# A change to a kernel

A Trainium2 kernel in raw Bass. Each change is traced through the code before it is run; then its result is given, and at the end why.

## The inputs

From the reference program:

~~~python
kernel_name = 'mk_adj_resnorm_d1_adj_r2_1de125'
_drawn_inputs = setup_inputs
def setup_inputs(seed: int=0):
    np.random.seed(seed)
    _w = jnp.asarray
    def _rec_inputs():
        import jax
        import jax.numpy as jnp
        _gk = jax.random.key(seed)
        x = -0.0005207 + 1.001 * jax.random.normal(jax.random.fold_in(_gk, 1), (2048, 256), jnp.float32)
        _a = jax.random.bernoulli(jax.random.fold_in(_gk, 2), 0.0078125, (2048, 2048))
        adj = _a.astype(jnp.int32)
        return (x, adj)
    x, adj = _rec_inputs()
    def _L0_gnn_setup():
        import jax, jax.numpy as jnp
        import numpy as np
        N = 2048
        STATE_DIM = 256
        OUTPUT_DIM = 256
        N_STEPS = 5
        W_STD = 0.02
        def _lin_params(key, out_dim, in_dim):
            W = jax.random.normal(key, (out_dim, in_dim), dtype=jnp.float32) * W_STD
            b = jnp.zeros((out_dim,), dtype=jnp.float32)
            return (W, b)
        key = jax.random.key(seed)
        ks = jax.random.split(key, 10)
        prop_state = jax.random.normal(ks[0], (N, STATE_DIM), dtype=jnp.float32)
        A = jax.random.randint(ks[1], (N, N), 0, 2, dtype=jnp.int64)
        in_W, in_b = _lin_params(ks[2], STATE_DIM, STATE_DIM)
        out_W, out_b = _lin_params(ks[3], STATE_DIM, STATE_DIM)
        r_W, r_b = _lin_params(ks[4], STATE_DIM, 3 * STATE_DIM)
        z_W, z_b = _lin_params(ks[5], STATE_DIM, 3 * STATE_DIM)
        h_W, h_b = _lin_params(ks[6], STATE_DIM, 3 * STATE_DIM)
        o1_W, o1_b = _lin_params(ks[7], STATE_DIM, STATE_DIM)
        o2_W, o2_b = _lin_params(ks[8], OUTPUT_DIM, STATE_DIM)
        return {'prop_state': prop_state, 'A': A, 'in_W': in_W, 'in_b': in_b, 'out_W': out_W, 'out_b': out_b, 'r_W': r_W, 'r_b': r_b, 'z_W': z_W, 'z_b': z_b, 'h_W': h_W, 'h_b': h_b, 'o1_W': o1_W, 'o1_b': o1_b, 'o2_W': o2_W, 'o2_b': o2_b}
    _L0_gnn_all = _L0_gnn_setup()
    _L0_gnn_in = {k: v for k, v in _L0_gnn_all.items() if k in ('in_W', 'in_b', 'out_W', 'out_b', 'r_W', 'r_b', 'z_W', 'z_b', 'h_W', 'h_b', 'o1_W', 'o1_b', 'o2_W', 'o2_b')}
    del _L0_gnn_all
    return {'x': x, 'adj': adj, 'L0_gnn_in_W': _L0_gnn_in['in_W'], 'L0_gnn_in_b': _L0_gnn_in['in_b'], 'L0_gnn_out_W': _L0_gnn_in['out_W'], 'L0_gnn_out_b': _L0_gnn_in['out_b'], 'L0_gnn_r_W': _L0_gnn_in['r_W'], 'L0_gnn_r_b': _L0_gnn_in['r_b'], 'L0_gnn_z_W': _L0_gnn_in['z_W'], 'L0_gnn_z_b': _L0_gnn_in['z_b'], 'L0_gnn_h_W': _L0_gnn_in['h_W'], 'L0_gnn_h_b': _L0_gnn_in['h_b'], 'L0_gnn_o1_W': _L0_gnn_in['o1_W'], 'L0_gnn_o1_b': _L0_gnn_in['o1_b'], 'L0_gnn_o2_W': _L0_gnn_in['o2_W'], 'L0_gnn_o2_b': _L0_gnn_in['o2_b']}
def setup_inputs(seed=0):
    import zlib
    import numpy as np
    out = dict(_drawn_inputs(seed))
    spreads = {'L0_gnn_in_b': (0.0, 0.1),
     'L0_gnn_out_b': (0.0, 0.1),
     'L0_gnn_r_b': (0.0, 0.8),
     'L0_gnn_z_b': (0.0, 0.8),
     'L0_gnn_h_b': (0.0, 0.797),
     'L0_gnn_o1_b': (0.0, 0.1),
     'L0_gnn_o2_b': (0.0, 0.1)}
    factors = {'L0_gnn_r_W': 8.0}
    for name, (base, spread) in spreads.items():
        noise = np.random.default_rng([zlib.crc32(name.encode()), seed]).standard_normal(out[name].shape)
        drawn = base * np.exp(spread * noise) if base else spread * noise
        out[name] = jnp.asarray(drawn.astype(out[name].dtype))
    for name, factor in factors.items():
        out[name] = (out[name] * factor).astype(out[name].dtype)
    return out
~~~

## The kernel

This version passes the check below. Parts that the changes do not touch are left out, as marked.

~~~python
import concourse.bass as bass
from concourse import mybir
from contextlib import ExitStack
F32 = mybir.dt.float32
F16 = mybir.dt.float16
F8 = mybir.dt.float8e4
I32 = mybir.dt.int32
U32 = mybir.dt.uint32
ACT = mybir.ActivationFunctionType
ALU = mybir.AluOpType
AX = mybir.AxisListType.X
RMAX = bass.bass_isa.ReduceOp.max
RADD = bass.bass_isa.ReduceOp.add
P = 128
N = 2048
D = 256
STEPS = 5
FT = D // P
JT = N // P
CW = 512
CH = N // CW
JC = CW // P
KT = 3 * FT
GD = 3 * D
GT = GD // P
# ... lines 26 to 28 left out
LAST = STEPS - 1
TOP = 2.0 ** 14
# ... lines 31 to 33 left out
LN_EPS = 1e-5
NEWTON = 3
PASSES = ((0, 0), (0, 1), (1, 0))
# ... lines 37 to 40 left out
Y_PLACE = {"y11": Y11, "y21": Y21, "y22": Y22, "t1": YT1, "t2": YT2, "t3": YT3, "t4": YT4}
PAIR_TILES = ((0, 0), (0, 1), (1, 1), (1, 0))
PAIR_ORDER = ((0, 1, 2, 3), (1, 2, 0, 3), (1, 2, 0, 3))
RS_ORDER = ("y11", "y22", "t12", "t3", "y21", "t4")
TURN_ORDER = {False: (0, 1, 2, 3), True: (0, 1, 3, 2)}
TJOBS = [(d, m) for d in range(2) for m in range(PAIRS)]
RING_A = 11
# ... lines 48 to 53 stand in the diff
    with ctx:
        def sb(name, shape, dt):
            return ctx.enter_context(nc.sbuf_tensor(name, shape, dt))
        def sem(name):
            return ctx.enter_context(nc.semaphore(name))
        def need(eng, s, value):
            if value > 0:
                eng.wait_ge(s, value)
# ... lines 62 to 86 left out
        state_t = sb("state_t", [P, FT, N], F32)
        sop_words = sb("sop_words", [P, NX * CW], F32)
        sop = sop_words[:, :].bitcast(F16).rearrange("p (o s n) -> p o s n", o=NX, s=2)
        split = sop_words[:, 0:4 * CW].bitcast(F16).rearrange("p (c s f n) -> p c s f n", c=2, s=2, f=FT)
        wss = sb("wss", [P, 4, 2, GD // 2], F16)
        w16 = sb("w16", [P, KT, 2, GD], F16)
        o16 = sb("o16", [P, FT, 2, 2 * D], F16)
# ... lines 94 to 98 left out
        hid = pq_words[:, 0:FT * CW].rearrange("p (k n) -> p k n", k=FT)
        hid16 = pq_words[:, FT * CW:slot_words].bitcast(F16).rearrange("p (k s n) -> p k s n", k=FT, s=2)
# ... lines 101 to 119 left out
        r_buf = tmp[:, 0:2 * CW].rearrange("p (f n) -> p f n", f=FT)
        z_buf = tmp[:, 2 * CW:4 * CW].rearrange("p (f n) -> p f n", f=FT)
        h_buf = tmp[:, 4 * CW:6 * CW].rearrange("p (f n) -> p f n", f=FT)
        rs16 = tmp[:, 6 * CW:8 * CW].bitcast(F16).rearrange("p (s f n) -> p s f n", s=2, f=FT)
# ... lines 124 to 136 left out
        bias_sb = sb("bias_sb", [P, 12], F32)
# ... lines 138 to 144 left out
        ln_mv = sb("ln_mv", [P, 2 * JC, 2], F32)
        ln_t = sb("ln_t", [P, 6, 2 * JC], F32)
        PX, SIG, PW, OMG, OMGP, UG, UO1, UO2, OM1, OM2, T0, T1, SIGX = [scal[:, i:i + 1] for i in range(13)]
        bank = [ctx.enter_context(nc.psum_tensor(f"bank{i}", [P, CW], F32)) for i in range(8)]
        bank_a, bank_b, bank_c, bank_e, bank_f = bank[0], bank[1], bank[2], bank[3], bank[7]
        gate_bank = bank[4:7]
# ... lines 151 to 186 left out
        s_c0, s_c1 = sem("s_c0"), sem("s_c1")
        s_act = sem("s_act")
        s_rs, s_rt, s_rsh, s_rsl = sem("s_rs"), sem("s_rt"), sem("s_rsh"), sem("s_rsl")
        s_keep, s_zh, s_new = sem("s_keep"), sem("s_zh"), sem("s_new")
        s_sph, s_spl = sem("s_sph"), sem("s_spl")
        s_ts, s_soph, s_sopl = sem("s_ts"), sem("s_soph"), sem("s_sopl")
        s_sfull, s_ssum, s_ssh, s_ssl = [sem(n) for n in ("s_sfull", "s_ssum", "s_ssh", "s_ssl")]
        s_turn = [[sem(f"s_turn{i}{b}") for b in range(2)] for i in range(3)]
        s_xs, s_xc, s_x22, s_xh, s_xl = sem("s_xs"), sem("s_xc"), sem("s_x22"), sem("s_xh"), sem("s_xl")
        s_o1, s_hid, s_hh, s_hl = sem("s_o1"), sem("s_hid"), sem("s_hh"), sem("s_hl")
# ... lines 197 to 202 stand in the diff
        def cols(c):
# ... lines 204 to 209 stand in the diff
            return g < 2 or t < LAST
        def y_order(t, g):
            if g == 0:
                return "y11", "y22", "t1", "t3", "t2", "y21", "t4"
# ... lines 214 to 231 left out
        def rs_before(n):
            t, c = n // CH, n % CH
            if t == 0:
                return FT * n
            pairs = 2 * (t - 1) + (1 if c >= 2 else 0)
            return FT * CH + len(RS_ORDER) * pairs + (FT * (c - 2) if t == LAST and c > 2 else 0)
# ... lines 238 to 247 left out
        def operand_block(xo, part, mm):
# ... lines 249 to 252 left out
            return 10 + 10 * part + 2 * (xo - XS1) + mm
        turn_blocks = (slice(0, 8), slice(8, 18), slice(18, 28))
# ... lines 255 to 262 left out
        def wait_turned(eng, f, n):
            for part in ((1, 2) if f else (0,)):
                for b in range(2):
                    need(eng, s_turn[part][b], 16 * turns(n, b))
# ... lines 267 to 276 stand in the diff
        def final_split_at(c):
            return CH + (0, 1, 4)[c]
        def turned(t, c):
            return {1: (c - 1, 0), 2: (c - 1, 1)} if t == 0 and c > 0 else {}
# ... lines 281 to 285 left out
        def store_rows(sp, c):
            for h in range(2):
                if c < 2 or (c == CH - 1 and h == 0):
                    sp.wait_ge(s_norm, JC * min(c, 2) + 2 * h + 2)
                else:
                    sp.wait_ge(s_norm_a, 2 * h + 2 if c == 2 else JC + 2)
# ... lines 292 to 295 left out
        def _(sp):
# ... lines 297 to 303 left out
            sp.dma_start(bias_sb[:, :], bias).then_inc(s_bias, 16)
# ... lines 305 to 316 left out
            for k in range(2 * JT):
# ... lines 318 to 323 left out
                if k in (11, 15, 19, 23):
                    f, part = (k - 11) // 8, (k - 11) // 4 % 2
                    ns = slice(part * N // 2, (part + 1) * N // 2)
                    sp.dma_start(state_t[:, f, ns], x_t[f * P:(f + 1) * P, ns]).then_inc(s_xt[f], 16)
# ... lines 328 to 391 left out
            for t in range(1, STEPS):
# ... lines 393 to 395 left out
                for at in range(4 * (t - 1) + 1, 4 * t + 1):
                    if at == 4 * LAST - 1:
                        sp.wait_ge(s_gate, GT * (CH * LAST + 2))
# ... lines 399 to 413 left out
        def _(pool):
# ... lines 415 to 441 left out
            pool.wait_ge(s_b2, 16)
            for c in range(CH):
                pool.wait_ge(s_xr[c % 2], 16 * (c // 2 + 1))
# ... lines 445 to 450 stand in the diff
                for k in range(FT):
                    act.wait_ge(s_fold, 3 * d + k + 1)
                    nc.scalar.copy(fold[:, FT * d + k, 0:CW], bank[FT * d + k][:, :])
                act.wait_ge(s_fold, 3 * d + 3)
                nc.scalar.copy(fold[:, FT * d:FT * d + FT, CW:GD],
                               bank[4 + d][:, :].rearrange("p (k m) -> p k m", k=FT)).then_inc(s_fev, 1)
            def cast_first_row():
                half_n = N // 2
                act.wait_ge(s_row0, 16)
                nc.scalar.activation(a8[:, 0, 0:half_n], stage[:, 0, 0:half_n], ACT.Copy,
                                     accum_out=mx[:, 5:6], saturate=False).then_inc(s_cast0, 1)
                act.wait_ge(s_adj[0], 16)
                nc.scalar.activation(a8[:, 0, half_n:], stage[:, 0, half_n:], ACT.Copy,
# ... lines 464 to 483 left out
            def split_hi(c, at, new, scale=SIGX):
# ... lines 485 to 490 left out
                if at == split_at(LAST, 2):
                    act.wait_ge(s_o1, FT)
                if at == split_at(LAST, 3):
                    act.wait_ge(s_o1, 2 * FT)
                nc.scalar.activation(split[:, c % 2, 0, :, :], state_t[:, :, cols(c)], ACT.Identity, scale=scale) \
                    .then_inc(s_sph, 1)
            def state_hi(t, p):
                act.wait_ge(s_new, FT * (CH * (t - 1) + 2 * p + 2))
                act.wait_ge(s_gate, GT * pair_at(t, p))
# ... lines 500 to 503 left out
                nc.scalar.activation(sop[:, YT1:, 0, :], state_sums_at, ACT.Identity, scale=SIGX).then_inc(s_soph, 1)
# ... lines 505 to 507 left out
            def rows_hi(n, f):
# ... lines 509 to 512 left out
                if f == 0:
                    act.wait_ge(s_new, state_done(at, 0))
# ... lines 515 to 519 left out
                    nc.scalar.activation(turn[:, 0:4 * P], new[:, 0, :], ACT.Identity, scale=SIGX).then_inc(s_xh, 1)
# ... lines 521 to 523 left out
            def rows_hi_x22(n):
                c = turn_chunk(n)
                act.wait_ge(s_new, state_done(n - n % CH + c, 1))
                nc.scalar.activation(turn_slots[turn_slot(n)][:, 8 * P:10 * P].rearrange("p (m n) -> p m n", m=2),
                                     state_t[:, 1, cols(c)].rearrange("p (m e n) -> p e m n", m=2, e=2)[:, 1],
                                     ACT.Identity, scale=SIGX).then_inc(s_x22, 1)
            def rows_hi_sums(n):
                act.wait_ge(s_xs, n + 1)
                act.wait_ge(s_x22, n + 1)
                nc.scalar.activation(turn_slots[turn_slot(n)][:, 10 * P:18 * P], row_sum_words(n), ACT.Identity,
                                     scale=SIGX).then_inc(s_xh, 1)
            def gate_act(n, gi):
                dst = (r_buf, z_buf, h_buf)[gi // FT]
                act.wait_ge(s_gate, GT * n + gi + 1)
                if gi < 2 * FT:
                    need(act, s_new, FT * n if n > CH and n % CH == 2 else FT * n + gi % FT - 1)
                nc.scalar.activation(dst[:, gi % FT, :], gate_bank[gi % 3][:, :],
                                     ACT.Tanh if gi >= 2 * FT else ACT.Sigmoid,
                                     bias=bias_sb[:, 4 + gi:5 + gi], scale=UG).then_inc(s_act, 1)
            def reset_hi(n, f):
                act.wait_ge(s_rs, FT * n + f + 1)
                nc.scalar.activation(rs16[:, 0, f, :], r_buf[:, f, :], ACT.Identity, scale=SIGX).then_inc(s_rsh, 1)
            def seed(n, c, gi):
                need(act, s_act, GT * n if n == CH * LAST + 2 and gi < 3 else GT * n + gi - 2)
                if n == CH * LAST + 2 and gi == 0:
                    act.wait_ge(s_hid, FT + 1)
                if n == CH * LAST + 2 and gi in (1, 2):
                    act.wait_ge(s_y, JC + (4 if gi == 1 else 2))
                nc.scalar.activation(gate_bank[gi % 3][:, :], deg[:, 0, cols(c)], ACT.Identity,
                                     scale=vdeg[:, 0, gi:gi + 1]).then_inc(s_c0, 1)
# ... lines 554 to 560 stand in the diff
                    elif c < CH - 1:
                        seed(n + 1, c + 1, gi - 3)
                    if gi < FT:
                        reset_hi(n, gi)
# ... lines 565 to 568 left out
                    if t < LAST and c == CH - 1 and gi == 4:
                        rows_hi(n, 0)
                    if n == 0 and gi == 2:
                        state_weight_hi()
                    if t == 0 and gi == 3 and c + 1 < CH:
                        split_hi(c + 1, split_at(t, c + 1), 0)
                    if t > 0 and c % 2 == 0 and gi == 2:
# ... lines 576 to 589 stand in the diff
                    nc.scalar.activation(hid[:, m, :], hidden_bank(c, m)[:, :], ACT.Tanh,
                                         bias=bias_sb[:, 10 + m:11 + m], scale=UO1).then_inc(s_hid, 1)
            def copy_p1(t, g):
                act.wait_ge(s_p1, 4 * (t - 1) + g + 1)
                need(act, s_yl, y_before(t, g))
                if g == 2:
                    act.wait_ge(s_new, FT * pair_at(t, 0) + 1)
                if g == 0 and t > 1:
                    act.wait_ge(s_new, FT * pair_at(t - 1, 1) + 1)
                nc.scalar.copy(sum_1, bank_a[:, :]).then_inc(s_sum1, 1)
            def y_hi(t, g, name):
# ... lines 601 to 621 left out
                act.wait_ge(s_gate, GT * (CH * t + (0 if g < 2 else 2)))
                if paired(t, g) and g % 2 and name == y_order(t, g)[0]:
                    act.wait_ge(s_sopl, 2 * pair_index(t, g // 2) + 2)
                nc.scalar.activation(y_dst(t, g, name)[:, 0, :], src, ACT.Copy, scale=PSC).then_inc(s_yh, 1)
# ... lines 626 to 628 left out
            def group(t, g):
# ... lines 630 to 651 left out
            def pair_seed(t, p, gate, s):
# ... lines 653 to 663 left out
                row, scale = pair_term(p, gate, s, 0)
# ... lines 665 to 675 left out
            def pair_act(t, p, gate, i):
# ... lines 677 to 684 left out
                nc.scalar.activation(h_pair[s] if gate == 2 else slot, slot, ACT.Tanh if gate == 2 else ACT.Sigmoid,
                                     bias=bias_sb[:, 4 + gi:5 + gi], scale=UG).then_inc(s_act, 1)
            def pair_reset_hi(t, p, name):
                n, sums = pair_at(t, p), 4 * pair_index(t, p)
                if name in ("y11", "y22", "y21"):
                    tile = {"y11": 0, "y22": 2, "y21": 3}[name]
                    act.wait_ge(s_rs, FT * n + tile + 1)
                    src, dst = r_pair[:, tile, :], rs_at[name][:, 0, :]
                elif name == "t12":
                    act.wait_ge(s_rt, sums + 3)
                    src, dst = rs_sums_12, rs_t12[:, :, 0, :]
                elif name == "t3":
                    act.wait_ge(s_rt, sums + 2)
                    src, dst = sum_v, rs_t3[:, 0, :]
                else:
                    act.wait_ge(s_rt, sums + 4)
                    src, dst = r_pair[:, 1, :], rs_at["t4"][:, 0, :]
# ... lines 702 to 741 left out
            for k in range(JT + 1, 2 * JT):
                cast_rows(k)
                if JT + 3 <= k < JT + 3 + CH:
                    c = k - JT - 3
                    act.wait_ge(s_dg, c + 1)
                    nc.scalar.copy(deg[:, 0, cols(c)], bank[p0_bank(1, 1)][:, :]).then_inc(s_deg_in, 1)
# ... lines 748 to 753 left out
            def degrees_even(c):
                act.wait_ge(s_dg, CH + c + 1)
                nc.scalar.copy(deg[:, 1, cols(c)], bank[4 + c][:, :]).then_inc(s_deg_even, 1)
# ... lines 757 to 771 left out
            for t in range(1, STEPS):
# ... lines 773 to 780 left out
                if t < LAST:
# ... lines 782 to 785 left out
                    group(t, 2)
                    state_hi(t, 1)
                    group(t, 3)
                    pair_gates(t, 1)
                else:
                    split_hi(0, final_split_at(0), CH * t + 2, SIG)
                    split_hi(1, final_split_at(1), CH * t + 2, SIG)
                    group(t, 2)
                    split_hi(2, split_at(t, 2), CH * t)
# ... lines 795 to 810 stand in the diff
            def link(ins):
                chain[0] += 1
                ins.then_inc(s_sc, 1)
                dve.wait_ge(s_sc, chain[0])
            for i, (lo, hi) in enumerate(X_PARTS):
                dve.wait_ge(s_x[i], 16)
                last = nc.vector.tensor_reduce(mx[:, 7 + i:8 + i], x_nat[:, lo:hi, :],
                                               mybir.AxisListType.XY, ALU.max, apply_absolute_value=True)
            link(last)
# ... lines 820 to 822 left out
            link(nc.vector.tensor_scalar(PX.bitcast(U32), T0.bitcast(U32), EXP_BITS, None, ALU.bitwise_and))
# ... lines 824 to 834 left out
            for d in range(2):
# ... lines 836 to 840 left out
                nc.vector.scalar_tensor_tensor(v_part[:, d, :], gw[:, FT * d + 1, :],
                                               bias_sb[:, FT * d + 1:FT * d + 2], v_part[:, d, :],
                                               ALU.mult, ALU.add).then_inc(s_vpart, 1)
# ... lines 844 to 856 left out
            def split_raw(done, dst, src, scale):
                nc.vector.tensor_scalar(dst[0], src, scale, None, ALU.mult).then_inc(s_wh, 1)
                dve.wait_ge(s_wh, done)
                nc.vector.scalar_tensor_tensor(dst[1], src, scale, dst[0], ALU.mult, ALU.subtract).then_inc(s_wl, 1)
# ... lines 861 to 894 left out
            def make_diag(d):
# ... lines 896 to 898 left out
                for j in range(JT):
                    last = nc.vector.tensor_scalar(diag[d][:, j, :], ident[:, :], degc[:, d, j:j + 1], None, ALU.mult)
# ... lines 901 to 905 left out
            for d in range(2):
                for m in range(GT):
                    part = v_part[:, d, feat(m)]
                    last = nc.vector.scalar_tensor_tensor(part, v_sum[:, d, feat(m)], 1.0, ident[:, :],
# ... lines 910 to 1010 left out
            def update(n, c, f):
                k = FT * n + f + 1
                dve.wait_ge(s_act, GT * n + 4 + f + 1)
                nc.vector.tensor_tensor(z_buf[:, f, :], z_buf[:, f, :], h_buf[:, f, :], ALU.mult).then_inc(s_zh, 1)
                dve.wait_ge(s_zh, k)
                dve.wait_ge(s_keep, k)
                nc.vector.tensor_tensor(state_t[:, f, cols(c)], z_buf[:, f, :], r_buf[:, f, :], ALU.subtract) \
                    .then_inc(s_new, 1)
            def gates(t, c):
# ... lines 1020 to 1056 left out
                if ahead:
                    degree_part(n + 1, (c + 1) % CH, 0)
                if t == 0 and c + 1 < CH:
                    split_lo(c + 1, split_at(t, c + 1))
# ... lines 1061 to 1071 stand in the diff
                    degree_part(n + 1, (c + 1) % CH, 1)
                if t == 0:
# ... lines 1074 to 1096 stand in the diff
                    dve.wait_ge(s_hid, k)
                    nc.vector.tensor_scalar(hid16[:, m, 0, :], hid[:, m, :], TOP, None, ALU.mult).then_inc(s_hh, 1)
                    dve.wait_ge(s_hh, k)
                    nc.vector.scalar_tensor_tensor(hid16[:, m, 1, :], hid[:, m, :], TOP, hid16[:, m, 0, :],
                                                   ALU.mult, ALU.subtract).then_inc(s_hl, 1)
            ln_chain = [0]
            def ln_link(ins):
                ln_chain[0] += 1
                ins.then_inc(s_ln, 1)
                dve.wait_ge(s_ln, ln_chain[0])
            def statistics(c, j):
                dve.wait_ge(s_y, JC * c + j + 1)
                return nc.vector.bn_stats(ln_st[:, (JC if c == CH - 1 else 0) + j, :], y[:, c % 2, j, :])
            def residual_rows(c, js):
                dve.wait_ge(s_xb, c + 1)
                for i, j in enumerate(js):
                    if c == CH - 1 or j % 2 == 0:
                        dve.wait_ge(s_o2, 2 * c + 1 + (j if c == CH - 1 else j // 2))
# ... lines 1115 to 1122 left out
            def add_rows(c, js):
                dve.wait_ge(s_xb, c + 1)
                for j in js:
                    dve.wait_ge(s_o2, 2 * c + 1 + (j if c == CH - 1 else j // 2))
                    rows = y[:, c % 2, j, :]
                    nc.vector.scalar_tensor_tensor(rows, head_rows(c, j), UO2, rows, ALU.mult, ALU.add) \
                        .then_inc(s_y, 1)
            def aggregate(js):
                for j in js:
                    last = nc.vector.bn_aggr(ln_mv[:, j, :], ln_st[:, j, :])
                ln_link(last)
            def inverse_root(n):
                var, a, b, r = [ln_t[:, i, 0:n] for i in range(4)]
                ln_link(nc.vector.tensor_scalar(var, ln_mv[:, 0:n, 1], LN_EPS, None, ALU.add))
                ln_link(nc.vector.tensor_scalar(a.bitcast(U32), var.bitcast(U32), 1, None, ALU.logical_shift_right))
                ln_link(nc.vector.tensor_scalar(r.bitcast(I32), a.bitcast(I32), -1.0, float(0x5F3759DF),
                                                ALU.mult, ALU.add))
                for _ in range(NEWTON):
                    ln_link(nc.vector.tensor_tensor(a, r, r, ALU.mult))
                    ln_link(nc.vector.scalar_tensor_tensor(b, a, -0.5, var, ALU.mult, ALU.mult))
                    ln_link(nc.vector.scalar_tensor_tensor(r, b, 1.5, r, ALU.add, ALU.mult))
            def variance(part):
                js = slice(part * JC, (part + 1) * JC)
                nc.vector.tensor_scalar(ln_t[:, 0, js], ln_mv[:, js, 1], LN_EPS, None, ALU.add).then_inc(s_var, 1)
            def inverse_root_by_act(part):
# ... lines 1148 to 1154 stand in the diff
                ln_link(nc.vector.scalar_tensor_tensor(r, b, 1.5, r, ALU.add, ALU.mult))
                nc.vector.scalar_tensor_tensor(mr, ln_mv[:, js, 0], -1.0, r, ALU.mult, ALU.mult).then_inc(s_rstd, 1)
            def normalize(c, at, js):
                for j in js:
                    nc.vector.tensor_scalar(y[:, c % 2, j, :], y[:, c % 2, j, :], ln_mv[:, at + j, 0:1],
                                            ln_t[:, 3, at + j:at + j + 1], ALU.subtract, ALU.mult).then_inc(s_norm, 1)
            def layer_norm(c):
                aggregate(range(JC))
                inverse_root(JC)
                normalize(c, 0, range(JC))
            def sums_u(t, g):
# ... lines 1166 to 1169 left out
                if g == 2:
                    dve.wait_ge(s_new, FT * pair_at(t, 0) + 4)
                if g == 0 and t > 1:
                    dve.wait_ge(s_new, FT * pair_at(t - 1, 1) + 4)
                nc.vector.tensor_tensor(sum_u, bank_b[:, :], sum_1, ALU.add).then_inc(s_sumu, 1)
            def sums_v(t, g):
# ... lines 1176 to 1178 left out
                nc.vector.tensor_tensor(sum_v, bank_e[:, :], sum_u, ALU.add).then_inc(s_u4, 1)
            def y_sum(t, g, name):
                at = 4 * (t - 1) + g
                if name == "y22":
                    dve.wait_ge(s_p7, at + 1)
                    dve.wait_ge(s_u4, at + 1)
                    nc.vector.tensor_tensor(sum_1, bank_f[:, :], sum_v, ALU.add).then_inc(s_y22, 1)
                elif name == "y12":
                    dve.wait_ge(s_p3, at + 1)
                    dve.wait_ge(s_y22, at + 1)
                    nc.vector.tensor_tensor(sum_v, bank_c[:, :], sum_v, ALU.add).then_inc(s_y12, 1)
                elif name == "y21":
                    dve.wait_ge(s_p4, at + 1)
                    dve.wait_ge(s_u4, at + 1)
                    nc.vector.tensor_tensor(sum_u, bank_f[:, :], sum_u, ALU.add).then_inc(s_y21, 1)
# ... lines 1194 to 1296 left out
            def group(t, g):
# ... lines 1298 to 1354 left out
            def pair_degree(t, p, gate, s):
                slot = pair_banks[gate][s][:, :]
                row, scale = pair_term(p, gate, s, 1)
# ... lines 1358 to 1484 left out
            for t in range(1, STEPS):
# ... lines 1486 to 1496 left out
                if t < LAST:
# ... lines 1498 to 1502 left out
                    group(t, 2)
                    state_sums(t, 1)
                    state_lo(t, 1)
                    group(t, 3)
                    pair_gates(t, 1)
                else:
                    split_lo(0, final_split_at(0), SIG)
                    split_lo(1, final_split_at(1), SIG)
                    group(t, 2)
                    split_lo(2, split_at(t, 2))
                    layer_norm(0)
                    group(t, 3)
# ... lines 1515 to 1529 stand in the diff
            ln_link(last)
            aggregate(range(JC, 2 * JC))
            variance(1)
            inverse_root_by_act(1)
            normalize(CH - 1, JC, range(JC // 2))
        @block.tensor
        def _(pe):
            for d in range(2):
                wide = [(bank[FT * d + k][:, :], k, 0, CW) for k in range(FT)]
                narrow = [(bank[4 + d][:, k * D:(k + 1) * D], k, CW, GD) for k in range(FT)]
                order = [(p, ct) for ct in range(FT) for p in wide] + [(p, ct) for p in narrow for ct in range(FT)]
                for (dst, k, lo, hi), ct in order:
                    pe.wait_ge(s_gwp[FT * d + ct], 32)
                    last = nc.tensor.matmul(dst, iow[:, FT * d + ct, feat(k)], gw[:, FT * d + ct, lo:hi],
                                            start=ct == 0, stop=ct == FT - 1)
                    if ct == FT - 1 and (lo == 0 or k == FT - 1):
                        last.then_inc(s_fold, 1)
# ... lines 1547 to 1565 left out
            for c in range(CH):
                for f in range(FT):
                    for j in range(JQ, JT):
                        for part in range(2):
                            last = adj_mm(bank[2 * c + f], a8, j, part, f, c)
                    last.then_inc(s_q0, 1)
# ... lines 1572 to 1600 left out
            for c in range(CH):
                for f in range(FT):
                    for j in range(JQ, JT):
                        for part in range(2):
                            last = adj_mm(bank[p0_bank(c, f)], at8, j, part, f, c)
# ... lines 1606 to 1612 left out
            def product(dst, at, xo, mo, pairs, first=True, final=True):
                pe.wait_ge(s_place[mo], 16 * (at + 1))
                for m in pairs:
                    for part in range(2):
                        last = nc.tensor.matmul(dst[:, :], xop[:, m // 2, operand_block(xo, part, m % 2), :],
# ... lines 1618 to 1620 left out
                                                skip_group_check=True)
                return last
            every = range(PAIRS)
            def group(t, g):
# ... lines 1625 to 1707 left out
            def gate_tile(t, c, gi):
                n = CH * t + c
                dst = gate_bank[gi % 3]
# ... lines 1711 to 1714 left out
                for i, k in enumerate(order):
# ... lines 1716 to 1721 left out
                    for wp, xp in PASSES:
# ... lines 1723 to 1728 left out
                        last = nc.tensor.matmul(dst[:, :], w16[:, k, wp, feat(gi)], rhs, start=False,
                                                stop=i == KT - 1 and (wp, xp) == PASSES[-1],
                                                skip_group_check=True)
                last.then_inc(s_gate, 1)
            def pair_product(t, p, gate, dst, name, weights, final=False):
# ... lines 1734 to 1741 left out
                for d in range(2):
# ... lines 1743 to 1746 left out
                    for wp, xp in PASSES:
                        last = nc.tensor.matmul(dst[:, :], weights(d, wp), yop[:, d, Y_PLACE[name], xp, :],
                                                start=False,
                                                stop=final and gate < 2 and d == 1 and (wp, xp) == PASSES[-1],
                                                skip_group_check=True)
                if gate == 2:
                    half_name = "t12" if name in ("t1", "t2") else name
                    pe.wait_ge(s_rsl, rs_before(pair_at(t, p)) + RS_ORDER.index(half_name) + 1)
                    for wp, xp in PASSES:
                        last = nc.tensor.matmul(dst[:, :], weights(2, wp), rs_at[name][:, xp, :], start=False,
                                                stop=final and (wp, xp) == PASSES[-1], skip_group_check=True)
                return last
            def pair_gate(t, p, gate):
# ... lines 1760 to 1765 left out
                if (t, p, gate) == (1, 0, 0):
                    pe.wait_ge(s_c1, seeds + 4)
# ... lines 1768 to 1771 left out
                else:
                    pe.wait_ge(s_c1, seeds + 1)
                    pair_product(t, p, gate, slots[0], "y11", block(0, 0)).then_inc(s_gp1, 1)
                    pe.wait_ge(s_c1, seeds + 2)
                    pair_product(t, p, gate, slots[1], "t2", block_sum(2)).then_inc(s_gp6, 1)
                    pe.wait_ge(s_c1, seeds + 3)
                    pair_product(t, p, gate, slots[2], "t1", block_sum(1)).then_inc(s_gp5, 1)
                    pe.wait_ge(s_c1, seeds + 4)
                    pair_product(t, p, gate, slots[3], "t3", block_sum(3)).then_inc(s_gp7, 1)
                for s in PAIR_ORDER[gate]:
# ... lines 1782 to 1784 left out
                    elif s == 1:
                        pe.wait_ge(s_g12, unit + 1)
                        pair_product(t, p, gate, slots[1], "y22", block_sum(4), final=True).then_inc(s_gate, 2)
                    elif s == 3:
                        pe.wait_ge(s_g21, unit + 1)
                        pair_product(t, p, gate, slots[3], "t4", block(1, 1), final=True).then_inc(s_gate, 1)
# ... lines 1791 to 1801 stand in the diff
                                                    split[:, c % 2, xp, k, :],
                                                    start=k == 0 and (wp, xp) == PASSES[0],
                                                    stop=k == FT - 1 and (wp, xp) == PASSES[-1],
                                                    skip_group_check=True)
# ... lines 1806 to 1836 stand in the diff
                gates(0, c)
            for t in range(1, STEPS):
                first_group(t)
                group(t, 1)
                for gate in range(3):
                    pair_gate(t, 0, gate)
                group(t, 2)
                group(t, 3)
                if t < LAST:
                    for gate in range(3):
                        pair_gate(t, 1, gate)
# ... lines 1848 to 1855 stand in the diff
    import concourse.bacc as bacc
    from concourse.bass_utils import run_bass_kernel_spmd
    x, adj = np.asarray(x), np.asarray(adj)
    gates = [np.asarray(w) for w in (L0_gnn_r_W, L0_gnn_z_W, L0_gnn_h_W)]
    biases = (L0_gnn_in_b, L0_gnn_out_b, L0_gnn_r_b, L0_gnn_z_b, L0_gnn_h_b, L0_gnn_o1_b)
    arrays = {
# ... lines 1862 to 1868 left out
        "bias": np.concatenate([np.asarray(b).reshape(FT, P).T for b in biases], axis=1),
# ... lines 1870 to 1879 left out
~~~

## The check

Each version is built for the chip and then run in the instruction-level simulator with its race detector on. The run must end, and the outputs must be finite and agree with the reference within bounds. A version can fail by a data race, a semaphore race, a deadlock, NaN or inf, wrong values, a read of memory that it has not written, or a refusal by the build. The simulator fills memory that was never written with NaN and refuses most reads of bytes that still belong to an earlier tile.

## Change 1, to the kernel above

~~~diff
--- before.py
+++ after.py
@@ -48,6 +48,8 @@
 GATE_JOBS = len(TJOBS) - RING_A
 X_PARTS = ((0, 4), (4, 8), (8, 12), (12, 14), (14, 16))
 HI_PARTS = ((0, 1), (1, 4), (4, 8), (8, 12), (12, 16))
+HW = CW // 2
+QUARTERS = [(h, f) for h in range(2) for f in range(FT)]
 DEG_ROWS = 7
 def gnn_program(nc, x, x_t, adj, adj_t, io_w, gate_w, o_w, bias, o2_b, out):
     ctx = ExitStack()
@@ -197,6 +199,8 @@
         s_o2, s_y, s_ln, s_norm = sem("s_o2"), sem("s_y"), sem("s_ln"), sem("s_norm")
         s_var, s_root, s_rstd, s_norm_a = sem("s_var"), sem("s_root"), sem("s_rstd"), sem("s_norm_a")
         s_finh, s_finl = sem("s_finh"), sem("s_finl")
+        s_qgate, s_qact, s_qzh, s_qnew = sem("s_qgate"), sem("s_qact"), sem("s_qzh"), sem("s_qnew")
+        s_qhh, s_pool = sem("s_qhh"), sem("s_pool")
         s_xr = [sem("s_xr0"), sem("s_xr1")]
         s_xb = sem("s_xb")
         s_out = [sem("s_out0"), sem("s_out1")]
@@ -204,6 +208,10 @@
             return slice(c * CW, (c + 1) * CW)
         def feat(f):
             return slice(f * P, (f + 1) * P)
+        def part_of(h):
+            return slice(h * HW, (h + 1) * HW)
+        def last_cols(h):
+            return slice((CH - 1) * CW + h * HW, (CH - 1) * CW + (h + 1) * HW)
         def pq_rows(t, c, k):
             return pq[:, c, k, :, :] if t == 0 else pq_late[:, c - 2, k, :, :]
         def paired(t, g):
@@ -267,10 +275,12 @@
         def p0_bank(c, f):
             return (2 * FT + 2 * c + f) % 8
         def hidden_bank(c, m):
+            if c == CH - 1:
+                return bank[(4, 7)[m]]
             return bank[m] if c == 2 else bank[4 + m]
         def head_rows(c, j):
             if c == CH - 1:
-                return bank[(0, 1, 6, 7)[j]][:, 0:D]
+                return bank[(0, 1, 5, 6)[j]][:, 0:D]
             return bank[2 + j // 2 if c == 2 else 6 - j // 2][:, (j % 2) * D:(j % 2 + 1) * D]
         def split_at(t, c):
             return c if t == 0 else CH + c
@@ -445,6 +455,21 @@
                 for j in range(JC):
                     last = nc.gpsimd.tensor_tensor(y[:, c % 2, j, :], y[:, c % 2, j, :], b2_all, ALU.add)
                 last.then_inc(s_xb, 1)
+            var, a, b, r, mr = [ln_t[:, i, 0:JC] for i in range(5)]
+            pool.wait_ge(s_var, 1)
+            nc.gpsimd.tensor_scalar(r, var, -0.5, None, ALU.pow).then_inc(s_pool, 1)
+            pool.wait_ge(s_pool, 1)
+            nc.gpsimd.tensor_tensor(a, r, r, ALU.mult).then_inc(s_pool, 1)
+            pool.wait_ge(s_pool, 2)
+            nc.gpsimd.tensor_tensor(b, a, var, ALU.mult).then_inc(s_pool, 1)
+            pool.wait_ge(s_pool, 3)
+            nc.gpsimd.tensor_scalar(a, b, -0.5, 1.5, ALU.mult, ALU.add).then_inc(s_pool, 1)
+            pool.wait_ge(s_pool, 4)
+            nc.gpsimd.tensor_tensor(r, a, r, ALU.mult).then_inc(s_pool, 1)
+            pool.wait_ge(s_pool, 5)
+            nc.gpsimd.tensor_tensor(b, ln_mv[:, 0:JC, 0], r, ALU.mult).then_inc(s_pool, 1)
+            pool.wait_ge(s_pool, 6)
+            nc.gpsimd.tensor_scalar(mr, b, -1.0, None, ALU.mult).then_inc(s_rstd, 1)
         @block.scalar
         def _(act):
             def fold_out(d):
@@ -554,7 +579,7 @@
             def gates(t, c):
                 n = CH * t + c
                 moves = turned(t, c)
-                for gi in range(GT):
+                for gi in range(2 * FT if n == CH * STEPS - 1 else GT):
                     gate_act(n, gi)
                     if gi < 3:
                         seed(n, c, gi + 3)
@@ -576,14 +601,31 @@
                         split_hi(c + 1, split_at(t, c + 1), CH * t)
                     if t == LAST and c == CH - 1 and gi == 0:
                         split_hi(2, final_split_at(2), n, SIG)
-                    if t == LAST and c == CH - 1 and gi == 3:
+                    if t == LAST and c == CH - 1 and gi == 2:
                         head_act(2)
-                    if t == LAST and c == CH - 1 and gi >= 4:
-                        last_split_hi(gi - 4)
-            def last_split_hi(f):
-                act.wait_ge(s_new, FT * (CH * STEPS - 1) + f + 1)
-                nc.scalar.activation(split[:, 1, 0, f, :], state_t[:, f, cols(CH - 1)], ACT.Identity, scale=SIG) \
-                    .then_inc(s_finh, 1)
+            def last_act(i):
+                h, f = QUARTERS[i]
+                gi = 2 * FT + f
+                act.wait_ge(s_qgate, i + 1)
+                nc.scalar.activation(h_buf[:, f, part_of(h)], gate_bank[gi % 3][:, part_of(h)], ACT.Tanh,
+                                     bias=bias_sb[:, 4 + gi:5 + gi], scale=UG).then_inc(s_qact, 1)
+            def last_split_hi(i):
+                h, f = QUARTERS[i]
+                act.wait_ge(s_qnew, i + 1)
+                nc.scalar.activation(split[:, 1, 0, f, part_of(h)], state_t[:, f, last_cols(h)], ACT.Identity,
+                                     scale=SIG).then_inc(s_finh, 1)
+            def last_hidden(i):
+                h, m = QUARTERS[i]
+                act.wait_ge(s_o1, FT * (CH - 1) + i + 1)
+                nc.scalar.activation(hid[:, m, part_of(h)], hidden_bank(CH - 1, m)[:, part_of(h)], ACT.Tanh,
+                                     bias=bias_sb[:, 10 + m:11 + m], scale=UO1).then_inc(s_hid, 1)
+                act.wait_ge(s_hid, FT * (CH - 1) + i + 1)
+                nc.scalar.activation(hid16[:, m, 0, part_of(h)], hid[:, m, part_of(h)], ACT.Copy, scale=TOP) \
+                    .then_inc(s_qhh, 1)
+            def normalize_act(c, j):
+                at = j if c == CH - 2 else JC + j
+                nc.scalar.activation(y[:, c % 2, j, :], y[:, c % 2, j, :], ACT.Identity, scale=ln_t[:, 3, at:at + 1],
+                                     bias=ln_t[:, 4, at:at + 1]).then_inc(s_norm_a, 1)
             def head_act(c):
                 for m in range(FT):
                     act.wait_ge(s_o1, FT * c + m + 1)
@@ -795,16 +837,27 @@
                     group(t, 3)
                     gates(t, 2)
                     gates(t, 3)
-            head_act(CH - 1)
-            for part, c, js in ((0, CH - 2, range(JC)), (1, CH - 1, range(JC // 2, JC))):
-                act.wait_ge(s_var, part + 1)
-                nc.scalar.activation(ln_t[:, 5, part * JC:(part + 1) * JC], ln_t[:, 0, part * JC:(part + 1) * JC],
-                                     ACT.Sqrt).then_inc(s_root, 1)
-                act.wait_ge(s_rstd, part + 1)
-                for j in js:
-                    at = part * JC + j
-                    nc.scalar.activation(y[:, c % 2, j, :], y[:, c % 2, j, :], ACT.Identity, scale=ln_t[:, 3, at:at + 1],
-                                         bias=ln_t[:, 4, at:at + 1]).then_inc(s_norm_a, 1)
+            last_act(0)
+            last_split_hi(0)
+            last_act(1)
+            last_split_hi(1)
+            last_act(2)
+            act.wait_ge(s_rstd, 1)
+            normalize_act(CH - 2, 0)
+            last_split_hi(2)
+            last_act(3)
+            last_hidden(0)
+            last_split_hi(3)
+            last_hidden(1)
+            last_hidden(2)
+            last_hidden(3)
+            for j in range(1, JC):
+                normalize_act(CH - 2, j)
+            act.wait_ge(s_var, 2)
+            nc.scalar.activation(ln_t[:, 5, JC:], ln_t[:, 0, JC:], ACT.Sqrt).then_inc(s_root, 1)
+            act.wait_ge(s_rstd, 2)
+            for j in range(JC // 2, JC):
+                normalize_act(CH - 1, j)
         @block.vector
         def _(dve):
             chain = [0]
@@ -1061,11 +1114,14 @@
                 between(3)
                 if t == 0:
                     late_sum(n, 2)
+                if t == LAST and c == CH - 1:
+                    head_split(2)
                 keep_part(n, c, 1)
+                if t == LAST and c == CH - 1:
+                    last_updates()
+                    return
                 if t == 0:
                     late_sum(n, 3)
-                if t == LAST and c == CH - 1:
-                    head_split(2)
                 update(n, c, 0)
                 between(4)
                 if ahead:
@@ -1074,23 +1130,52 @@
                     late_sum(n, 4)
                 if c == CH - 1 and t < LAST:
                     rows_lo(n, 0)
-                if t == LAST and c == CH - 1:
-                    last_split_lo(0)
                 update(n, c, 1)
-                if t == LAST and c == CH - 1:
-                    add_rows(2, range(JC // 2))
-                    last_split_lo(1)
-                    add_rows(2, range(JC // 2, JC))
                 if c == CH - 1 and t < LAST:
                     row_sums(n)
                     rows_lo(n, 1)
                 if ahead:
                     degree_part(n + 1, (c + 1) % CH, 2)
                 between(5)
-            def last_split_lo(f):
-                dve.wait_ge(s_finh, f + 1)
-                nc.vector.scalar_tensor_tensor(split[:, 1, 1, f, :], state_t[:, f, cols(CH - 1)], SIG,
-                                               split[:, 1, 0, f, :], ALU.mult, ALU.subtract).then_inc(s_finl, 1)
+            def last_update(i):
+                h, f = QUARTERS[i]
+                z, r = z_buf[:, f, part_of(h)], r_buf[:, f, part_of(h)]
+                dve.wait_ge(s_qact, i + 1)
+                nc.vector.tensor_tensor(z, z, h_buf[:, f, part_of(h)], ALU.mult).then_inc(s_qzh, 1)
+                dve.wait_ge(s_qzh, i + 1)
+                dve.wait_ge(s_keep, FT * (CH * STEPS - 1) + f + 1)
+                nc.vector.tensor_tensor(state_t[:, f, last_cols(h)], z, r, ALU.subtract).then_inc(s_qnew, 1)
+            def last_split_lo(i):
+                h, f = QUARTERS[i]
+                dve.wait_ge(s_finh, i + 1)
+                nc.vector.scalar_tensor_tensor(split[:, 1, 1, f, part_of(h)], state_t[:, f, last_cols(h)], SIG,
+                                               split[:, 1, 0, f, part_of(h)], ALU.mult, ALU.subtract) \
+                    .then_inc(s_finl, 1)
+            def last_hidden_lo(i):
+                h, m = QUARTERS[i]
+                dve.wait_ge(s_qhh, i + 1)
+                nc.vector.scalar_tensor_tensor(hid16[:, m, 1, part_of(h)], hid[:, m, part_of(h)], TOP,
+                                               hid16[:, m, 0, part_of(h)], ALU.mult, ALU.subtract).then_inc(s_hl, 1)
+            def last_updates():
+                add_rows(2, range(JC // 2))
+                statistics(2, 0)
+                statistics(2, 1)
+                add_rows(2, range(JC // 2, JC))
+                statistics(2, 2)
+                stats = statistics(2, 3)
+                last_update(0)
+                ln_link(stats)
+                aggregate(range(JC))
+                variance(0)
+                last_split_lo(0)
+                for i in range(1, 3):
+                    last_update(i)
+                    last_split_lo(i)
+                last_update(3)
+                last_hidden_lo(0)
+                last_split_lo(3)
+                for i in range(1, 4):
+                    last_hidden_lo(i)
             def head_split(c):
                 for m in range(FT):
                     k = FT * c + m + 1
@@ -1148,7 +1233,7 @@
                 js = slice(part * JC, (part + 1) * JC)
                 var, a, b, r, mr, root = [ln_t[:, i, js] for i in range(6)]
                 dve.wait_ge(s_var, part + 1)
-                dve.wait_ge(s_root, part + 1)
+                dve.wait_ge(s_root, part)
                 ln_link(nc.vector.reciprocal(r, root))
                 ln_link(nc.vector.tensor_tensor(a, r, r, ALU.mult))
                 ln_link(nc.vector.scalar_tensor_tensor(b, a, -0.5, var, ALU.mult, ALU.mult))
@@ -1515,15 +1600,7 @@
                     layer_norm(1)
                     gates(t, 2)
                     gates(t, 3)
-            statistics(2, 0)
-            statistics(2, 1)
-            head_split(CH - 1)
-            statistics(2, 2)
-            ln_link(statistics(2, 3))
-            aggregate(range(JC))
-            variance(0)
             add_rows(CH - 1, range(JC // 2))
-            inverse_root_by_act(0)
             add_rows(CH - 1, range(JC // 2, JC))
             for j in range(JC):
                 last = statistics(CH - 1, j)
@@ -1791,11 +1868,8 @@
             def head_hidden(c):
                 if c == 1:
                     pe.wait_ge(s_y, JC)
-                if c < CH - 1:
-                    pe.wait_ge(s_spl, final_split_at(c) + 1)
+                pe.wait_ge(s_spl, final_split_at(c) + 1)
                 for k in range(FT):
-                    if c == CH - 1:
-                        pe.wait_ge(s_finl, k + 1)
                     for m in range(FT):
                         for wp, xp in PASSES:
                             last = nc.tensor.matmul(hidden_bank(c, m)[:, :], o16[:, k, wp, feat(m)],
@@ -1806,31 +1880,68 @@
                         if k == FT - 1:
                             last.then_inc(s_o1, 1)
             def head_out(c):
-                if c == CH - 1:
-                    pe.wait_ge(s_act, GT * CH * STEPS)
-                elif 0 < c:
+                if 0 < c:
                     pe.wait_ge(s_y, JC * c)
-                groups = [[(j, k)] for j in range(JC) for k in range(FT)] if c < CH - 1 else \
-                    [[(j, k) for j in range(JC)] for k in range(FT)]
-                for group in groups:
-                    for j, k in group:
+                for j in range(JC):
+                    for k in range(FT):
                         if j == 0:
                             pe.wait_ge(s_hl, FT * c + k + 1)
                         for wp, xp in PASSES:
                             last = nc.tensor.matmul(head_rows(c, j), hid16[:, k, xp, j * P:(j + 1) * P],
                                                     o16[:, k, wp, D:2 * D],
-                                                    start=k == 0 and (wp, xp) == PASSES[0]
-                                                    and (c == CH - 1 or j % 2 == 0),
+                                                    start=k == 0 and (wp, xp) == PASSES[0] and j % 2 == 0,
                                                     stop=k == FT - 1 and (wp, xp) == PASSES[-1],
                                                     skip_group_check=True)
-                        if k == FT - 1 and (c == CH - 1 or j % 2):
+                    if j % 2:
+                        last.then_inc(s_o2, 1)
+            def last_gate(i):
+                n, (h, f) = CH * STEPS - 1, QUARTERS[i]
+                gi = 2 * FT + f
+                dst = gate_bank[gi % 3][:, part_of(h)]
+                pe.wait_ge(s_c1, GT * n + gi + 1)
+                for k in (2, 3, 0, 1, 4, 5):
+                    if k >= 2 * FT:
+                        pe.wait_ge(s_rsl, rs_before(n) + k - 2 * FT + 1)
+                    for wp, xp in PASSES:
+                        rhs = pq_rows(LAST, CH - 1, k)[:, xp, part_of(h)] if k < 2 * FT else \
+                            rs16[:, xp, k - 2 * FT, part_of(h)]
+                        last = nc.tensor.matmul(dst, w16[:, k, wp, feat(gi)], rhs, start=False,
+                                                stop=k == KT - 1 and (wp, xp) == PASSES[-1], skip_group_check=True)
+                last.then_inc(s_qgate, 1)
+            def last_hidden(h):
+                for k in range(FT):
+                    pe.wait_ge(s_finl, FT * h + k + 1)
+                    for m in range(FT):
+                        for wp, xp in PASSES:
+                            last = nc.tensor.matmul(hidden_bank(CH - 1, m)[:, part_of(h)], o16[:, k, wp, feat(m)],
+                                                    split[:, 1, xp, k, part_of(h)],
+                                                    start=h == 0 and k == 0 and (wp, xp) == PASSES[0],
+                                                    stop=k == FT - 1 and (wp, xp) == PASSES[-1],
+                                                    skip_group_check=True)
+                        if k == FT - 1:
+                            last.then_inc(s_o1, 1)
+            def last_out(h):
+                if h == 1:
+                    pe.wait_ge(s_qact, len(QUARTERS))
+                for k in range(FT):
+                    pe.wait_ge(s_hl, FT * (CH - 1 + h) + k + 1)
+                    for j in range(h * JC // 2, (h + 1) * JC // 2):
+                        for wp, xp in PASSES:
+                            last = nc.tensor.matmul(head_rows(CH - 1, j), hid16[:, k, xp, j * P:(j + 1) * P],
+                                                    o16[:, k, wp, D:2 * D],
+                                                    start=k == 0 and (wp, xp) == PASSES[0],
+                                                    stop=k == FT - 1 and (wp, xp) == PASSES[-1],
+                                                    skip_group_check=True)
+                        if k == FT - 1:
                             last.then_inc(s_o2, 1)
             def gates(t, c):
                 for gi in range(GT):
+                    if t == LAST and c == CH - 1 and gi >= 2 * FT:
+                        break
                     gate_tile(t, c, gi)
+                    if t == LAST and c == CH - 1 and gi == 2:
+                        head_hidden(2)
                     if t == LAST and c == CH - 1 and gi == 3:
-                        head_hidden(2)
-                    if t == LAST and c == CH - 1 and gi == 5:
                         head_out(2)
             pe.wait_ge(s_wl, 4)
             for c in range(CH):
@@ -1848,8 +1959,12 @@
                 else:
                     gates(t, 2)
                     gates(t, 3)
-            head_hidden(CH - 1)
-            head_out(CH - 1)
+            for i in range(len(QUARTERS)):
+                last_gate(i)
+            for h in range(2):
+                last_hidden(h)
+            for h in range(2):
+                last_out(h)
 def kernel(x, adj, L0_gnn_in_W, L0_gnn_in_b, L0_gnn_out_W, L0_gnn_out_b, L0_gnn_r_W, L0_gnn_r_b, L0_gnn_z_W,
            L0_gnn_z_b, L0_gnn_h_W, L0_gnn_h_b, L0_gnn_o1_W, L0_gnn_o1_b, L0_gnn_o2_W, L0_gnn_o2_b):
     import numpy as np
~~~

### Trace

1. The diff, hunk by hunk.
 - `HW` = 256; `QUARTERS` = (0,0),(0,1),(1,0),(1,1).
 - Six new semaphores: `s_qgate`, `s_qact`, `s_qzh`, `s_qnew`, `s_qhh`, `s_pool`.
 - `part_of` and `last_cols` give column halves of 256.
 - For c=3, `hidden_bank` becomes banks 4 and 7, and `head_rows` becomes banks 0, 1, 5, 6.
 - GpSimd gains an inverse root over `ln_t` rows 0 to 4, columns 0:4.
 - ScalarE's last `gates` stops at gi=3, `head_act(2)` moves to gi=2, and quarter functions follow.
 - VectorE's last `gates` moves `head_split(2)` up, calls `last_updates()` and returns; its tail shrinks. `s_root` is waited at `part`.
 - TensorE's last `gates` stops at gi=3, then `last_gate`, `last_hidden` and `last_out` run.

2. GpSimd chain. `pool.wait_ge(s_var, 1)` is met by `variance(0)`, which writes `ln_t[:, 0, 0:4]` after a linked `aggregate`. Each later instruction waits for the previous one through `s_pool` 1 to 6. The arithmetic is r=var^-0.5, a=r², b=a·var, a=1.5-0.5b, r=a·r, b=mean·r, mr=-b, one Newton step and a correct bias. All operands lie in SBUF, so the rule that GpSimd cannot touch PSUM is kept. The Trainium skill does not say whether power is offered on GpSimd; no printed line speaks against it.

3. Could `s_rstd` and `s_root` be met by the wrong increment? GpSimd gives `s_rstd` 1. VectorE gives the second after `dve.wait_ge(s_root, 1)`. ScalarE raises `s_root` only after its `act.wait_ge(s_rstd, 1)`. Row 5 columns 4:8 are written by the remaining Sqrt before VectorE's `reciprocal`. The order of the two increments is therefore forced.

4. Counts. `s_o1` is 6 after chunks 0 to 2; `last_hidden` on TensorE adds four in (h,m) order, and ScalarE waits 7, 8, 9, 10. `s_hl` is 6 after `head_split(2)`, then 7 to 10; `last_out(0)` waits 7, 8 and `last_out(1)` waits 9, 10. `s_norm_a` reaches 4 for chunk 2 and 6 for chunk 3, which are the values in `store_rows`. `s_o2` gets four for chunk 3, one per j. All agree.

5. Deadlock at the tail. ScalarE: act0, split0, act1, split1, act2, wait `s_rstd` 1. That needs `variance(0)`, which VectorE reaches after `add_rows(2)` and `last_update(0)`, needing only `head_out(2)` and `s_qact` 1. Then split2 needs `s_qnew` 3; VectorE reaches `last_update(2)` after `last_split_lo(1)`, satisfied by split1. ScalarE's `last_hidden(0)` needs `s_o1` 7, from `s_finl` 1 and 2. VectorE's `last_hidden_lo(0)` needs `s_qhh` 1, and `last_split_lo(3)` needs split3, which follows `last_hidden(0)` on ScalarE. No cycle appears.

6. The moved `head_act(2)`. TensorE runs `head_hidden(2)` after gate tile 2 and needs `s_spl` 9; `split_hi(2, ...)` is issued by ScalarE at gi=0. The matching low split on VectorE is in lines left out. `head_split(2)` precedes `keep_part(n, c, 1)`; tile 3 needs its seed, issued at gi=0, and its degree part, also in left-out lines. The printed lines show no circle.

7. Removed waits. The old `update` waited on `s_act` for gi=4+f; the new one waits on `s_qact`, raised on ScalarE after gate 3, so z has been written. `s_keep` 39+f stays. Reuse of `h_buf` is covered by the `s_new` wait in `gate_act` for n=19. `hid` and `hid16` are rewritten only after `s_o1` 7, whose matmuls come after `head_out(2)` on TensorE and after VectorE's `head_split(2)` via `s_finl`. These close.

8. Accumulation bits. `last_hidden` sets `start` only for h=0, k=0. That clears the whole bank, so the h=1 columns start clear and the first pass overwrites them. The Trainium skill's PSUM page says `first_mm` clears the bank's bits and a clear bit means overwrite. A start at h=1 would have been harmless to finished data, and its absence is sound as well. Values agree.

9. Bank reuse between stages. Banks 5 and 6 go to output rows j=2,3 only after `pe.wait_ge(s_qact, len(QUARTERS))`. Bank 4 goes to the hidden layer after `s_finl` 1, which follows gate 3's read. Banks 0 and 1 were read by `head_act(2)` before that. Closed.

10. Bank sharing inside a stage. QUARTERS 0 and 2 both use gi=4, `gate_bank[1]`, bank 5, columns 0:256 and 256:512; quarters 1 and 3 use bank 6. What holds `last_gate(2)` until `last_act(0)` has read bank 5? TensorE's waits are `s_c1` at gi+1 (already met for quarter 0) and `s_rsl` (also met). Nothing waits for `s_qact` before `last_out(1)`. So TensorE writes bank 5 columns 256:512 with ScalarE's Tanh of columns 0:256 unordered, on the same partitions.

11. Could the time between make it harmless? `last_gate(1)` is 18 matmuls of 256 columns, so bank 5 has some slack. Bank 6 has less: `last_act(1)` stands behind `last_split_hi(0)`, which waits for `s_qnew` 1. VectorE raises that after four row additions in `add_rows`, four `statistics` and two operations for `last_update(0)`. TensorE meanwhile goes through `last_gate(2)` into `last_gate(3)`, writing bank 6 as ScalarE reads it. Overlap is plausible and no line prevents it.

12. Hidden banks 4 and 7 have the same shape. ScalarE's `last_hidden(0)` reads bank 4 columns 0:256 after `s_o1` 7. TensorE's `last_hidden(1)` writes columns 256:512 once `s_finl` is 3, which follows split2, placed before `last_hidden(0)` on ScalarE. Again nothing orders the two. The PSUM page states that a TensorE write and a ScalarE access to one bank and quadrant collide even at disjoint columns. Unchanged `head_rows` users for c<3 raise `s_o2` only when both halves of a bank are complete, so readers there never share a bank with the writer.

13. Weighing. Counts, waits, bits and values close; the unordered accesses of steps 10 to 12 remain. Bytes are disjoint, so only a bank-level conflict can be reported; whether the detector works at bank level is the remaining doubt. The forecast is a PSUM bank conflict, first met between `last_gate(2)` or `last_gate(3)` and the Tanh of quarter 0 or 1.

Verdict before the run: it fails with a data race (chance of passing: 36 in 100).

### Result

The version was refused by the build.

~~~text
AssertionError: tensor_scalar on nc.gpsimd: op0=pow and op1=bypass must each be one of bypass, add, subtract, mult, max, min, is_equal, is_gt, is_ge, is_le, is_lt, the Pool engine's TENSOR_SCALAR op set (neuron-cc: NCC_IXCG966 "Instruction engine check failed (Pool)"; a bit-vector op pair is a Vector-engine-only form there, NCC_IBIR766). not_equal and the bit-vector ops run on nc.vector.tensor_scalar; divide, pow, mod and abs_max on neither engine's tensor_scalar
  line 1992, in kernel: gnn_program(nc, *args, out)
  line 423, in gnn_program: @block.gpsimd
  line 460, in _: nc.gpsimd.tensor_scalar(r, var, -0.5, None, ALU.pow).then_inc(s_pool, 1)
~~~

## Trying a fix

The message names the Pool seed, `nc.gpsimd.tensor_scalar(r, var, -0.5, None, ALU.pow)`, line 460 of the kernel file. Its op0 is pow, and the Pool operation set ends at arithmetic, min, max and comparisons; pow is open to neither engine's `tensor_scalar`. Change 1 added this line, the only printed pow. Steps 2 of the trace had left its legality open. A repair needs a seed from allowed operations. The shift in `inverse_root` is a bit-vector form, so it must stay on VectorE: after `variance(0)` two instructions there write the integer estimate into row 3. That estimate is coarser than pow, so the single Newton step no longer suffices; GpSimd runs `NEWTON` = 3 of them with multiply and add. `s_pool` 1 hands over the seed.

~~~diff
--- before.py
+++ after.py
@@ -457,17 +457,17 @@
                 last.then_inc(s_xb, 1)
             var, a, b, r, mr = [ln_t[:, i, 0:JC] for i in range(5)]
+            pool_chain = [1]
+            def pool_link(ins):
+                pool_chain[0] += 1
+                ins.then_inc(s_pool, 1)
+                pool.wait_ge(s_pool, pool_chain[0])
             pool.wait_ge(s_var, 1)
-            nc.gpsimd.tensor_scalar(r, var, -0.5, None, ALU.pow).then_inc(s_pool, 1)
             pool.wait_ge(s_pool, 1)
-            nc.gpsimd.tensor_tensor(a, r, r, ALU.mult).then_inc(s_pool, 1)
-            pool.wait_ge(s_pool, 2)
-            nc.gpsimd.tensor_tensor(b, a, var, ALU.mult).then_inc(s_pool, 1)
-            pool.wait_ge(s_pool, 3)
-            nc.gpsimd.tensor_scalar(a, b, -0.5, 1.5, ALU.mult, ALU.add).then_inc(s_pool, 1)
-            pool.wait_ge(s_pool, 4)
-            nc.gpsimd.tensor_tensor(r, a, r, ALU.mult).then_inc(s_pool, 1)
-            pool.wait_ge(s_pool, 5)
-            nc.gpsimd.tensor_tensor(b, ln_mv[:, 0:JC, 0], r, ALU.mult).then_inc(s_pool, 1)
-            pool.wait_ge(s_pool, 6)
+            for _ in range(NEWTON):
+                pool_link(nc.gpsimd.tensor_tensor(a, r, r, ALU.mult))
+                pool_link(nc.gpsimd.tensor_tensor(b, a, var, ALU.mult))
+                pool_link(nc.gpsimd.tensor_scalar(a, b, -0.5, 1.5, ALU.mult, ALU.add))
+                pool_link(nc.gpsimd.tensor_tensor(r, a, r, ALU.mult))
+            pool_link(nc.gpsimd.tensor_tensor(b, ln_mv[:, 0:JC, 0], r, ALU.mult))
             nc.gpsimd.tensor_scalar(mr, b, -1.0, None, ALU.mult).then_inc(s_rstd, 1)
         @block.scalar
@@ -1168,4 +1168,9 @@
                 aggregate(range(JC))
                 variance(0)
+                dve.wait_ge(s_var, 1)
+                var, a, r = [ln_t[:, i, 0:JC] for i in (0, 1, 3)]
+                ln_link(nc.vector.tensor_scalar(a.bitcast(U32), var.bitcast(U32), 1, None, ALU.logical_shift_right))
+                nc.vector.tensor_scalar(r.bitcast(I32), a.bitcast(I32), -1.0, float(0x5F3759DF),
+                                        ALU.mult, ALU.add).then_inc(s_pool, 1)
                 last_split_lo(0)
                 for i in range(1, 3):
~~~

Every Pool operation is now mult or add, and the seed is the form that `inverse_root` already uses. `s_pool` runs from 1 to 14: VectorE gives the first increment, GpSimd the rest after waiting for it, so no increment can be mistaken. Three Newton steps give the accuracy of `layer_norm`. The build fault should be gone. The unordered halves of banks 4 to 7 in steps 10 to 12 remain, and a detector that works by bank would report them. Chance of passing: 50 in 100.

The patched version failed with a data race.

~~~text
PsumBankConflict: PSUM bank conflict (core 0): Activation READ(bank5) and the earlier PE WRITE(bank5) both use PSUM bank 5, partitions 0-31, and nothing orders them: the earlier instruction is PE instruction #4409 and engine Activation is only synchronized with PE instructions through #4389. Two engines may not access one 2048-byte PSUM bank within the same 32-partition quadrant at the same time, reads included and whether or not their bytes overlap (here partitions 0-127 on PE and 0-127 on Activation): the bank is one single-ported RAM per partition and the hardware does not arbitrate. On trn2 the NEFF runs to completion and NRT reports TRAINIUM_NC_ERROR_TYPE_PSUM_COLLISION (NRT_EXEC_COMPLETED_WITH_ERR, code 1004), a colliding read can return corrupted data and a colliding Activation or DVE write is mostly dropped; measured for every pairing of a PE write, an Activation read or write and a DVE read or write in one block, clean across quadrants and across banks. Order the two with a semaphore wait, or put them on different banks. (neuron-cc's scheduler fences such pairs, in a pass co
~~~

### A second try, on top of the first

The build now accepts the kernel: the first fault is gone, and the one it hid shows, the fault of step 10. The message gives bank 5, read by Activation, with PE write #4409, while Activation is synchronized only through #4389; its end is cut. Quarter 0's Tanh waits for `s_qgate` 1, the end of `last_gate(0)`. After the 18 matmuls of `last_gate(1)` in bank 6, `last_gate(2)` writes bank 5 again without waiting for that read. Quarters 1 and 3 share bank 6 alike, and by step 12 the hidden halves share banks 4 and 7. TensorE has to wait for the earlier half's reader: `s_qact` i-1 before gate quarters 2 and 3, and `s_hid` 8 before the second hidden half. Waits serve here.

~~~diff
--- before.py
+++ after.py
@@ -1904,4 +1904,6 @@
                 gi = 2 * FT + f
                 dst = gate_bank[gi % 3][:, part_of(h)]
+                if h == 1:
+                    pe.wait_ge(s_qact, i - 1)
                 pe.wait_ge(s_c1, GT * n + gi + 1)
                 for k in (2, 3, 0, 1, 4, 5):
@@ -1915,4 +1917,6 @@
                 last.then_inc(s_qgate, 1)
             def last_hidden(h):
+                if h == 1:
+                    pe.wait_ge(s_hid, FT * CH)
                 for k in range(FT):
                     pe.wait_ge(s_finl, FT * h + k + 1)
~~~

The waits put each first-half read before the second-half writes in banks 5, 6, 4 and 7. No circle arises: Tanh 1 needs `s_qnew` 1, whose `add_rows` need only `head_out(2)`, issued earlier. `s_hid` 8 needs `s_o1` 8 and `s_qnew` 4, both free of the second hidden half. The output rows use one bank each. What remains is a conflict from left-out lines or a wrong value in the GpSimd chain; both look unlikely. Chance of passing: 80 in 100.

The patched version passed the check.

The run confirms both cures together, the Newton chain and the waits on `s_qact` and `s_hid`; neither wait was tested alone, and the patched version was not run on a chip. TensorE's second-half writes no longer overlap the first-half reads of the same bank, while `last_gate(1)` in bank 6 may still run beside the Tanh of quarter 0. The seed moves to VectorE. "whose `add_rows` need only `head_out(2)`" is false: `add_rows` also waits for `s_xb` 3, which GpSimd raises before its root chain.

## Why change 1 failed

The build's rule for the Pool engine decides the first case. Before the change this root ran through `inverse_root_by_act(0)`, from ScalarE's Sqrt and VectorE's `reciprocal`. The second rule is the Trainium skill's PSUM page: two engines may not access one bank and quadrant at once. Earlier, each `h` gate and each hidden `m` filled its bank once in the last chunk, so no second half was written during a read.

On a chip. The build refuses this version, so no program exists and nothing reaches a chip.

The trace in hindsight. Step 2 went wrong. It had no op set for `ALU.pow` on `nc.gpsimd` and closed on "no printed line speaks against it", so legality was taken from silence. The printed kernel gave a warning: `inverse_root` builds the same quantity on VectorE from a shift, `float(0x5F3759DF)` and Newton steps, and `inverse_root_by_act` uses a ScalarE Sqrt and `reciprocal`; no printed line of the kernel before the change uses pow.

Step 5 is inexact in "needing only `head_out(2)` and `s_qact` 1": `add_rows` also waits for `s_xb` 3 and `last_update(0)` for `s_keep` 39. The `s_xb` wait makes no circle, because GpSimd raises it before its root chain.

Steps 10 to 12 found a second, real fault. The run after the first try reported the conflict of step 10 in bank 5, which also settles the doubt of step 13: the detector works by bank. Bank 6 and the hidden banks of step 12 were mended before any run could report them.

Step 13 and the verdict were right that the version fails, but named the fault that stood second: the build refused the version before any run.

To carry over. When a change moves arithmetic to GpSimd with `tensor_scalar`, check each ALU op against the Pool op set that the message lists, where pow is absent, before tracing semaphores. Separately, when a change lets two engines access one PSUM bank within the same 32-partition quadrant, order the two accesses or use different banks, even where their bytes are disjoint. Here, with both halves in one bank, the writer of the second column half has to wait for the reader of the first.
